# A change to a kernel

A Trainium2 kernel in raw Bass. Each change is traced through the code before it is run; then its result is given, and at the end why.

## The inputs

From the reference program:

~~~python
kernel_name = 'mk_metaformer_d1_conv_nchw256_r4_01f3b1'
~~~

The reference program's inputs, by name, type and shape:

~~~text
x: float32 [8, 64, 32, 32]
L0_conv_Wqkv: float32 [192, 64]
L0_conv_bqkv: float32 [192]
L0_conv_Wout: float32 [64, 64]
L0_conv_bout: float32 [64]
L0_ffn_Wr: float32 [64, 8]
L0_ffn_br: float32 [8]
L0_ffn_W1: float32 [8, 64, 128]
L0_ffn_b1: float32 [8, 128]
L0_ffn_W2: float32 [8, 128, 64]
L0_ffn_b2: float32 [8, 64]
L0_ffn_gamma: float32 [64]
L0_ffn_beta: float32 [64]
~~~

## The kernel

This version passes the check below. Parts that the changes do not touch are left out, as marked.

~~~python
from contextlib import ExitStack
import concourse.bass as bass
from concourse import mybir
from concourse.alu_op_type import AluOpType as ALU
F32 = mybir.dt.float32
F16 = mybir.dt.float16
BF16 = mybir.dt.bfloat16
U32 = mybir.dt.uint32
ACT = mybir.ActivationFunctionType
AX_X = mybir.AxisListType.X
P = 128
B, C, N = 8, 64, 1024
NP = B // 2
CH = N // P
G2 = 2 * CH
HALF = N // 2
HEADS = 8
D = C // HEADS
E, F = 8, 128
TOP = 2
RSQRT = 13.314428630185905
RS_A0, RS_A1, RS_A2, RS_A3 = -3.0727744284785232, 1.6324990948619877, 2.8033168883754556, 4.4108093219280375
CAPACITY = float(-(-(B * N * 5 // 4) // E))
EPS_C, EPS_T = 1e-6, 1e-5
S_U, S_W = 16.0, 64.0
# ... lines 26 to 38 left out
def build_program(nc, x_tok, x_cha, small, w12, consts, constb, out):
    with ExitStack() as ctx:
        def sb(name, shape, dt=F32):
            return ctx.enter_context(nc.sbuf_tensor(name, shape, dt))
        def sem(name):
            return ctx.enter_context(nc.semaphore(name))
# ... lines 45 to 47 left out
        w12_sb = sb("w12_sb", [P, E * F])
        XT = sb("XT", [P, NP, N])
        X = sb("X", [P, NP, N])
        T = sb("T", [P, NP, N])
        UT = sb("UT", [P, NP, CH, P + 2])
        U = sb("U", [P, NP, N])
        SQ = sb("SQ", [P, 2, N])
        UF = sb("UF", [P, NP, N])
        HI = sb("HI", [P, NP, N], F16)
        LO = sb("LO", [P, NP, N], F16)
# ... lines 58 to 64 stand in the diff
        w1hl = sb("w1hl", [P, E, 2, F], F16)
        w2c = sb("w2c", [P, E * C])
        b2c = sb("b2c", [P, E])
        bst = sb("bst", [P, NP, CH, 6])
        v1 = sb("v1", [P, NP * G2])
        rt1 = sb("rt1", [P, NP, G2])
        Gs = sb("Gs", [P, 2, 2 * (P + 2)])
        p1s = sb("p1s", [P, 2, 2, C])
# ... lines 73 to 82 left out
        RW = sb("RW", [P, 2, HALF])
        bst2 = sb("bst2", [P, NP, CH, 6])
        v2 = sb("v2", [P, NP * G2])
        nwt = sb("nwt", [P, 3, NP * G2])
# ... lines 87 to 114 stand in the diff
        c2 = sb("c2", [P, B])
        gtab = sb("gtab", [P, 1])
        mhalf = sb("mhalf", [P, 1])
        gc2 = sb("gc2", [P, 1])
        def w(name, p0=0, p1=P):
            a, b = OFF_W[name]
            return wsm[p0:p1, a:b]
        def cf(name, p0=0, p1=P):
            a, b = OFF_C[name]
            return cst[p0:p1, a:b]
# ... lines 125 to 127 left out
        def moments(i):
            src = small_bank[0][:, 0:HALF].rearrange("p (g r) -> p g r", r=32)
# ... lines 130 to 137 left out
        WQ, WK = slice(0, C), slice(C, 2 * C)
        pA = ctx.enter_context(nc.psum_tensor("pA", [P, N], F32))
        pB = ctx.enter_context(nc.psum_tensor("pB", [P, N], F32))
        pC = ctx.enter_context(nc.psum_tensor("pC", [P, N], F32))
        pS = ctx.enter_context(nc.psum_tensor("pS", [P, HALF], F32))
# ... lines 143 to 149 stand in the diff
        def pair_view(ap):
            return ap.rearrange("p (l c) -> p l c", l=2)
        ps_g = [q[:, 0:2 * G1] for q in small_bank]
        ps_p1 = [pair_view(q[:, 260:388]) for q in small_bank]
        ps_vb = [pair_view(q[:, 0:128]) for q in small_bank]
        ps_s = [pair_view(q[:, 128:256]) for q in small_bank]
        ps_aw = pB[:, 0:HALF]
        ps_b1, ps_mt, ps_cb = ps_p1, ps_vb, [q[:, 388:392] for q in small_bank]
# ... lines 158 to 172 stand in the diff
        s_xh = [[sem(f"s_xh{p}{h}") for h in range(2)] for p in range(2)]
        s_x = [sem(f"s_x{p}") for p in range(NP)]
        s_ut = [sem(f"s_ut{p}") for p in range(NP)]
# ... lines 176 to 184 stand in the diff
        def split3(engine, link, b, n, src, done):
            to = slice(b, b + n)
            link(engine.tensor_copy(R3[:, to, 0, :], src))
            engine.tensor_tensor(rd[:, to, :], src, R3[:, to, 0, :], ALU.subtract)
            link(engine.tensor_tensor(R3[:, to, 1, :], src, R3[:, to, 0, :], ALU.subtract))
            engine.tensor_tensor(R3[:, to, 2, :], rd[:, to, :], R3[:, to, 1, :], ALU.subtract).then_inc(done, 1)
        def add_residual(engine, queue, p, h):
# ... lines 192 to 194 left out
            engine.tensor_tensor(OUT[:, p, cols], V[:, p, cols], T[:, p, cols], ALU.add).then_inc(s_fin[2 * p + h], 1)
        def scale1(engine, queue, p):
            queue.wait_ge(s["pow1"], p // 2 + 1)
            for j0 in (0, CH // 2):
                j1 = j0 + CH // 2
                engine.tensor_tensor(
# ... lines 201 to 203 left out
                    .broadcast_to([P, CH // 2, 2, C]), ALU.mult).then_inc(s_ut[p], 1)
        @block.sync
        def _(sp):
            for p in range(2):
                sp.dma_start(XT[:, p, 0:HALF], x_tok[:, p, 0:HALF]).then_inc(s_xh[p][0], 16)
            sp.dma_start(wsm[:, :], small).then_inc(s_wsm, 16)
            for p in range(2, NP):
                sp.dma_start(XT[:, p, :], x_tok[:, p, :]).then_inc(s_xt[p], 16)
            for p in range(NP):
                for b in range(2):
                    for h in range(2):
                        sp.dma_start(X[h * C:(h + 1) * C, p, b * HALF:(b + 1) * HALF],
# ... lines 216 to 223 stand in the diff
            for p in range(1, NP):
                for half, src, done in ((0, HI, s["hi"]), (1, LO, s["lo"])):
# ... lines 226 to 232 stand in the diff
                        sp.dma_start(ST[half * C:(half + 1) * C, 2 * p:2 * p + 2, h * HALF:(h + 1) * HALF],
                                     src[h * C:(h + 1) * C, p, :].rearrange("c (b n) -> c b n", b=2)
                                     ).then_inc(s_st[p + 1], 16)
            for p in range(NP):
                for b in range(2):
                    if (p, b) == (NP - 1, 1):
                        for i in range(2):
                            sp.wait_ge(s_fin[2 * p + b], i + 1)
# ... lines 241 to 244 left out
                    sp.wait_ge(s_fin[2 * p + b], 1)
# ... lines 246 to 251 left out
        def _(act):
# ... lines 253 to 263 left out
            def evac_u(p):
                act.wait_ge(s["tb"], p + 1)
                nc.scalar.copy(U[:, p, :], ut[:, :]).then_inc(s["u"], 1)
            def softmax_exp(g):
                act.wait_ge(s["sms"], g + 1)
                for l in range(2):
                    last = nc.scalar.activation(Ex[:, g, l, :], sm[:, g, l, :], ACT.Exp, bias=nmx[:, g, l:l + 1],
                                                accum_out=ssum[:, g, 0, l:l + 1])
                last.then_inc(s["exs"], 1)
            def evac_b1(g):
                act.wait_ge(s["b1"], g + 1)
                nc.scalar.copy(B1s[:, g, :, :], ps_b1[g]).then_inc(s["b1s"], 1)
            def evac_mt(g):
                act.wait_ge(s["mt"], g + 1)
                nc.scalar.copy(MTs[:, 2 * g:2 * g + 2, :], ps_mt[g]).then_inc(s["mts"], 1)
            def split_w1(h):
# ... lines 280 to 287 stand in the diff
                    act.wait_ge(s["sc"], p - 1)
                nc.scalar.copy(SR[:, p % 2, :], ps_st[p][:, 0:2 * P]).then_inc(s["sr"], 1)
            def square_means():
                act.wait_ge(s["sc"], 2)
                nc.scalar.activation(msq[:, :].rearrange("p (g h) -> p g h", h=2), moments(0),
                                     ACT.Square).then_inc(s["msq"], 1)
            def square_t(p, b):
                act.wait_ge(s["t"], 2 * p + b + 1)
                cols = slice(b * HALF, (b + 1) * HALF)
                nc.scalar.activation(UF[:, p, cols], T[:, p, cols], ACT.Square).then_inc(s["sq2"], 1)
            def round_hi(p, b):
                act.wait_ge(s_uf[2 * p + b], 1)
# ... lines 300 to 336 left out
            nc.scalar.activation(UF[:, NP - 1, 0:HALF], cv[NP - 1][0], ACT.Identity,
                                 bias=cbs[:, B - 2:B - 1]).then_inc(s["cvb"], 1)
            evac_scores(1)
# ... lines 340 to 370 stand in the diff
                cols = slice(b * HALF, (b + 1) * HALF)
                nc.scalar.activation(SQ[:, 1, cols], y_ps[:, cols], ACT.Square,
                                     bias=c2[:, B - 2 + b:B - 1 + b]).then_inc(s["sq3"], 1)
            def evac_rows_last(b):
                act.wait_ge(s["row3"], NP + b)
                act.wait_ge(s["mom3"], NP - 2)
                nc.scalar.copy(RW[:, 1, b * P:(b + 1) * P], ps_last[b]).then_inc(s["rw3"], 1)
            def evac_z_last():
                act.wait_ge(s["gc"], 1)
                nc.scalar.activation(ZS[:, NP - 1, HALF:N], y_ps[:, HALF:N], ACT.Identity, bias=gc2[:, :],
                                     scale=w("gamma")).then_inc(s["zs"], 1)
# ... lines 382 to 386 left out
            def gelu(step, i):
                bias = gelu_bias(*unit(step, i))
# ... lines 389 to 391 left out
                nc.scalar.activation(H[:, step % 2, i, :], h_ps[i][:, :], ACT.Gelu, bias=bias,
                                     scale=1.0 / (S_U * S_W)).then_inc(s["gelu"], 1)
            def square_z(p):
                act.wait_ge(s["mm2"], TOP * (p + 1))
# ... lines 396 to 398 left out
                for n, b in enumerate((1, 0)):
                    if n:
                        act.wait_ge(s["zs"], 2 * p + 1)
                    cols = slice(b * HALF, (b + 1) * HALF)
                    nc.scalar.activation(SQ[:, p % 2, cols], y_ps[:, cols], ACT.Square,
                                         bias=c2[:, 2 * p + b:2 * p + b + 1]).then_inc(s["sq3"], 1)
            def evac_rows3(p):
                act.wait_ge(s["row3"], p + 1)
                if p >= 2:
# ... lines 408 to 414 stand in the diff
            gelu(1, 1)
            round_hi(1, 1)
            for b in range(2):
# ... lines 418 to 448 left out
        def _(pool):
            count = [0]
            def link(ins):
                count[0] += 1
                ins.then_inc(s["pool"], 1)
                pool.wait_ge(s["pool"], count[0])
            nc.gpsimd.memset(wz[:, :], 1.0).then_inc(s["wz"], 1)
            nc.gpsimd.memset(UT[:, :, :, 0:P + 2:P + 1], 1.0).then_inc(s["ones"], 1)
            nc.gpsimd.memset(bvbd[:, :], 0.0).then_inc(s["bvz"], 1)
            def low(p, b):
                if p == NP - 1:
                    pool.wait_ge(s["hi3"], b + 1)
                else:
                    pool.wait_ge(s["hi"], 2 * p + b + 1)
# ... lines 463 to 485 stand in the diff
                if p >= 2:
                    pool.wait_ge(s["mm2"], TOP * (p - 1))
                for k in range(TOP):
                    for b in range(2):
                        nc.gpsimd.tensor_tensor(w2g[:, p % 2, b, k, :], w2c[:, bass.ds(experts[k][b] * C, C)],
                                                wk[:, 2 * p + b, k:k + 1].broadcast_to([P, C]),
                                                ALU.mult).then_inc(s["g2"], 1)
            def root_last(b):
                pool.wait_ge(s["mh"], 1)
                pool.wait_ge(s["red3"], NP + b)
                cols = slice(b * G2 // 2, (b + 1) * G2 // 2)
                nc.gpsimd.tensor_tensor(r3[:, NP - 1, cols], v3[:, NP - 1, cols],
                                        mhalf[:, 0:1].broadcast_to([P, G2 // 2]), ALU.pow).then_inc(s["pow3"], 1)
# ... lines 499 to 505 stand in the diff
            pool.wait_ge(s["iota"], E)
            for h in range(2):
                nc.gpsimd.memset(wrbd[h * C:(h + 1) * C, 2 * E + h:2 * E + h + 1], C ** -0.5).then_inc(s["wrz"], 1)
                nc.gpsimd.memset(sqbd[h * C:(h + 1) * C, 2 * E + 2 + h:2 * E + 3 + h], 1.0).then_inc(s["wrz"], 1)
                pool.wait_ge(s["wrz"], 2 * h + 2)
            pool.wait_ge(s_ut[0], 2)
# ... lines 512 to 539 stand in the diff
            low(1, 0)
            gather_w2(1, experts)
            low(2, 0)
            low(2, 1)
# ... lines 544 to 562 left out
        def _(dve):
            count = [0]
            def link(ins, between=None):
                count[0] += 1
                ins.then_inc(s["dve"], 1)
                if between:
                    between()
                dve.wait_ge(s["dve"], count[0])
# ... lines 571 to 614 left out
                nc.vector.tensor_reduce(nmx[:, g, :], sm[:, g, :, :], AX_X, ALU.max, negate=True).then_inc(s["sms"], 1)
# ... lines 616 to 633 left out
            def turned_stats(p, b):
# ... lines 635 to 638 left out
                last.then_inc(s["bt"], 1)
            def squared_stats():
                dve.wait_ge(s["sc"], 2)
                dve.wait_ge(s["msq"], 1)
                nc.vector.tensor_tensor(square_sums(bst2, 0, 2), moments(1), msq[:, :].rearrange("p (g h) -> p g h", h=2),
                                        ALU.subtract).then_inc(s["bt"], 1)
            def rstd2():
                dve.wait_ge(s["bt"], NP + 1)
                dve.wait_ge(s["pow1"], NP // 2)
# ... lines 648 to 669 stand in the diff
                for j in range(CH):
                    last = token_stats(p, j)
            link(last)
# ... lines 673 to 693 left out
            turned_stats(2, 0)
            turned_stats(2, 1)
            turned_stats(3, 0)
# ... lines 697 to 767 stand in the diff
                                               over_e(i8_view[:, k, :]), ALU.is_equal)
            link(last)
            for k in range(TOP):
                last = nc.vector.tensor_tensor(be(hb[:, k, :]), be(hot_view[:, k, :]),
                                               w("b1T").unsqueeze(1).broadcast_to([P, B, E]), ALU.mult)
            link(last)
            for k in range(TOP):
                nc.vector.reduce_sum(b1s[:, k, :], be(hb[:, k, :]), AX_X).then_inc(s["b1d"], 1)
            dve.wait_ge(s["wkd"], 1)
            dve.wait_ge(s["b1d"], TOP)
# ... lines 778 to 792 left out
            def evac_z(p):
                dve.wait_ge(s["mm2"], TOP * (p + 1))
                for b in range(2):
# ... lines 796 to 800 left out
                    nc.vector.tensor_scalar(ZS[:, p, cols], y_ps[:, cols], c2[:, i:i + 1], w("gamma"),
                                            ALU.add, ALU.mult).then_inc(s["zs"], 1)
            def rstd3(p):
                dve.wait_ge(s["mom3"], p + 1)
                pm = moments_of(pM)
                nc.vector.tensor_scalar(by_half(v3[:, p, :]), pm[:, 0], RSQRT, RSQRT * EPS_T, ALU.mult,
                                        ALU.add).then_inc(s["red3"], 1)
                dve.wait_ge(s["red3"], p + 1)
                if p == 0:
                    dve.wait_ge(s["pow2"], 1)
                else:
                    dve.wait_ge(s["pow3"], p)
# ... lines 813 to 821 stand in the diff
                nc.vector.tensor_tensor(V[:, p, cols], ZS[:, p, cols], rb3[p][h], ALU.mult).then_inc(s["vv"], 1)
            def evac_z_first():
                dve.wait_ge(s["sq3"], 2 * NP - 1)
                nc.vector.tensor_scalar(ZS[:, NP - 1, 0:HALF], y_ps[:, 0:HALF], c2[:, B - 2:B - 1], w("gamma"),
                                        ALU.add, ALU.mult).then_inc(s["zs"], 1)
            def variance_last(b):
                dve.wait_ge(s["mom3"], NP + b)
                nc.vector.tensor_scalar(v3[:, NP - 1, b * G2 // 2:(b + 1) * G2 // 2].rearrange("p (q r) -> p q r", r=2),
                                        ps_last[b].rearrange("p (q r) -> p q r", r=32)[:, :, 0:2], 1.0, EPS_T,
                                        ALU.mult, ALU.add).then_inc(s["red3"], 1)
# ... lines 832 to 863 left out
        def _(pe):
            mm = nc.tensor.matmul
            def half(ap, b):
                return ap[b * C:(b + 1) * C]
            def gram(p):
# ... lines 869 to 883 left out
                    last = nc.tensor.transpose(ut[:, j * P:(j + 1) * P], UT[:, p, j, 1:P + 1], cf("ident"))
# ... lines 885 to 943 left out
                    last = nc.tensor.transpose(tt[:, j * P:(j + 1) * P], T[:, p, j * P:(j + 1) * P], cf("ident"))
# ... lines 945 to 967 left out
            def turn_scores(p):
# ... lines 969 to 975 left out
                    last = nc.tensor.transpose(ps_sc[p // 2][:, at:at + P], SR[:, p % 2, b * P:(b + 1) * P], cf("ident"))
                last.then_inc(s["sc"], 1)
# ... lines 978 to 982 left out
            def moment_columns(bank, n, rw, done):
                for k in range(n):
                    last = nc.tensor.transpose(bank[:, k * P:(k + 1) * P], rw[:, k * P:(k + 1) * P], cf("ident"))
                last.then_inc(done, 1)
            def turn(dst, l):
                return nc.tensor.transpose(dst, R3[:, l, :, :].rearrange("p k g -> p (k g)"), cb("identb"))
            def spread(dst, j0, n, p):
# ... lines 990 to 1021 stand in the diff
                        i = 2 * (b * CH // 2 + k) + h
# ... lines 1023 to 1036 stand in the diff
                    pe.wait_ge(s["vv"], min(2 * p + h, 2 * NP - 4))
                spread(rb3[p][h], h * CH // 2, CH // 2, p).then_inc(s["rb3"], 1)
            def centre_w1():
# ... lines 1040 to 1051 stand in the diff
                    for h in range(2):
                        last = mm(ps_w2[h][:, e * C:(e + 1) * C], half(w12_sb[:, HALF + e * F:HALF + (e + 1) * F], h),
                                  half(cf("cend"), h)[:, 0:C], start=True, stop=True)
                if part:
                    last.then_inc(s["w2p"], 1)
            def warm_up(n):
                pe.wait_ge(s["wz"], 1)
# ... lines 1059 to 1061 left out
            pe.wait_ge(s_cst, 16)
            pe.wait_ge(s_wsm, 16)
# ... lines 1064 to 1099 left out
            squares(1)
            turn_t(3, 0)
            turn_scores(0)
            turn_t(3, 1)
# ... lines 1104 to 1140 stand in the diff
                                  src[h * C:(h + 1) * C, p, b * HALF:(b + 1) * HALF],
                                  start=(n == 0), stop=(n == 2))
                last.then_inc(s["mm1"], 1)
            def residual3(p, batches=(0, 1)):
# ... lines 1145 to 1147 left out
                for b in batches:
                    if p == 0:
                        pe.wait_ge(s_uf[4 + b], 1)
# ... lines 1151 to 1188 left out
            def columns_last(b):
                pe.wait_ge(s["rw3"], NP + b)
                nc.tensor.transpose(ps_last[b], RW[:, 1, b * P:(b + 1) * P], cf("ident")).then_inc(s["mom3"], 1)
# ... lines 1192 to 1194 left out
            def spread_last(b):
                pe.wait_ge(s["pow3"], NP + b)
                for k in range(CH // 2):
                    for h in range(2):
                        i = b * G2 // 2 + 2 * k + h
                        dst = rb3[NP - 1][0][:, k * P:(k + 1) * P] if b == 0 else rb_last[k // 2][:, k % 2 * P:(k % 2 + 1) * P]
                        last = mm(half(dst, h), r3[:, NP - 1, i:i + 1].broadcast_to([P, C]), cf("ident"),
# ... lines 1202 to 1209 stand in the diff
            up(1, 1)
            residual3(0, (1,))
            down(0, 1)
# ... lines 1213 to 1257 left out
def kernel(x, L0_conv_Wqkv, L0_conv_bqkv, L0_conv_Wout, L0_conv_bout, L0_ffn_Wr, L0_ffn_br, L0_ffn_W1, L0_ffn_b1,
# ... lines 1259 to 1286 left out
    zero = np.zeros((C, C), np.float32)
# ... lines 1288 to 1313 left out
~~~

## The check

Each version is built for the chip and then run in the instruction-level simulator with its race detector on. The run must end, and the outputs must be finite and agree with the reference within bounds. A version can fail by a data race, a semaphore race, a deadlock, NaN or inf, wrong values, a read of memory that it has not written, or a refusal by the build. The simulator fills memory that was never written with NaN and refuses most reads of bytes that still belong to an earlier tile.

## Change 1, to the kernel above

~~~diff
--- before.py
+++ after.py
@@ -58,7 +58,7 @@
         ST = sb("ST", [P, B, N], F16)
         H = sb("H", [P, 2, 2, N])
         ZS, V, OUT = U, XT, XT
-        w1f = SQ[:, 0, :]
+        w1f = SQ[:, 0, 0:HALF]
         wTc = sb("wTc", [P, 3 * C])
         wvc = sb("wvc", [P, C])
         bqs = sb("bqs", [P, 1])
@@ -87,28 +87,40 @@
         r2 = sb("r2", [P, NP, G2])
         v3 = sb("v3", [P, NP, G2])
         r3 = sb("r3", [P, NP, G2])
-        rd = sb("rd", [P, 2, G2])
-        R3 = sb("R3", [P, 2, 3, G2], BF16)
-        RR = sb("RR", [3 * G2, 2, P], BF16)
+        rd = sb("rd", [P, 3, G2])
+        R3 = sb("R3", [P, 3, 3, G2], BF16)
+        RR = sb("RR", [3 * G2, 3, P], BF16)
         sw = sb("sw", [P, NP * P])
         wrbd = sb("wrbd", [P, 32])
         sqbd = sb("sqbd", [P, 32])
         msq = sb("msq", [P, 2 * G2])
         SR = sb("SR", [P, 2, 2 * P])
-        brz = sb("brz", [P, B * E])
-        ssw = sb("ssw", [P, B * E])
-        ones_m = sb("ones_m", [P, P])
-        rout = sb("rout", [P, 4, B * E])
-        rx = sb("rx", [P, 2, (E + 1) * B])
-        rsm = sb("rsm", [P, 8, B])
-        m8 = sb("m8", [P, B, 8])
-        i8 = sb("i8", [P, B, 8], U32)
-        wk = sb("wk", [P, B, TOP])
+        cendS = sb("cendS", [P, P])
+        ones = sb("ones", [B, P])
+        s8 = sb("s8", [P, B])
+        lm = sb("lm", [P, B + 1, E])
+        ls = sb("ls", [P, E])
+        nlm = sb("nlm", [B, 1])
+        ex = sb("ex", [B, E])
+        es = sb("es", [B, 1])
+        ri = sb("ri", [B, 1])
+        fe = sb("fe", [B, 2, E])
+        rout = sb("rout", [B, E])
+        ex2 = sb("ex2", [B, E])
+        es2 = sb("es2", [B, 1])
+        ri2 = sb("ri2", [B, 1])
+        m8 = sb("m8", [B, 8])
+        i8 = sb("i8", [B, 8], U32)
+        e01 = sb("e01", [B, TOP])
+        de = sb("de", [B, 1])
+        eu = sb("eu", [B, 1])
+        dn = sb("dn", [B, 1])
+        val = sb("val", [B, 2 * TOP])
+        mk = sb("mk", [B, B, 2 * TOP])
+        wk = sb("wk", [P, B, 2 * TOP])
         w1g = sb("w1g", [P, 2, TOP, 2, 2, F], F16)
         w2g = sb("w2g", [P, 2, 2, TOP, C])
         iota = sb("iota", [P, E])
-        i8f = sb("i8f", [P, TOP, B])
-        hot = sb("hot", [P, TOP, B * E])
         hb = sb("hb", [P, 3, B * E])
         b1s = sb("b1s", [P, TOP, B])
         wz = sb("wz", [P, HALF], BF16)
@@ -143,7 +155,7 @@
         pM = ctx.enter_context(nc.psum_tensor("pM", [P, HALF], F32))
         ut, tt = pA, pA
         cv = [[pC[:, 0:HALF], pC[:, HALF:N]], [pS[:, :], pB[:, HALF:N]]] * 2
-        rb = [[pB[:, HALF:N], pA[:, HALF:N]], [pS[:, :], pM[:, :]], [pC[:, 0:HALF], pC[:, HALF:N]], [pS[:, :], pM[:, :]]]
+        rb = [[pB[:, HALF:N], pB[:, 0:HALF]], [pS[:, :], pM[:, :]], [pC[:, 0:HALF], pC[:, HALF:N]], [pS[:, :], pM[:, :]]]
         h_ps, y_ps = [pA, pB], pC
         G1 = P + 2
         small_bank = [pS, pB]
@@ -158,15 +170,15 @@
         ps_w1 = [pC[:, HALF:N], pA[:, 0:HALF]]
         ps_w2 = [pC[:, 0:HALF // 2], pC[:, HALF:HALF + HALF // 2]]
         ps_st, ps_sc = [pM, pM, pM, pC], [pS, pB]
-        ps_rt2 = pA[0:3 * G2, 0:P].bitcast(BF16)
+        ps_rt2 = pS[0:3 * G2, 0:3 * P // 2].bitcast(BF16)
         ps_rt3 = [pS[0:3 * G2, 0:P // 2].bitcast(BF16)] * (NP - 1)
         rb3 = [[pS[:, :], pS[:, :]]] * (NP - 2) + [[pS[:, :], pB[:, HALF:N]], [pA[:, 0:HALF]]]
         rb_last = [pA[:, HALF:HALF + HALF // 2], pM[:, 0:HALF // 2]]
         ps_last = [pM[:, 0:P], pB[:, 0:P]]
         ps_i8, ps_hot, ps_hb = (pS[:, 0:TOP * B], pS[:, HALF // 4:HALF // 4 + TOP * B * E],
                                 pS[:, HALF // 2:HALF // 2 + 2 * B * E])
-        ps_lg = pM[:, 0:B * E]
-        px = [pB[:, i * B * E:(i + 1) * B * E] for i in range(3)]
+        ps_lq, ps_bc = pM[:, 2 * P:2 * P + B * E], pM[:, 3 * P:3 * P + 2 * TOP * B]
+        ps_lg, ps_load = [pM[0:B, 3 * P - (i + 1) * E:3 * P - i * E] for i in range(2)]
         s_cst, s_cstb, s_wsm, s_w1, s_w2 = sem("s_cst"), sem("s_cstb"), sem("s_wsm"), sem("s_w1"), sem("s_w2")
         s_uf = [sem(f"s_uf{i}") for i in range(B)]
         s_xt = [sem(f"s_xt{p}") for p in range(NP)]
@@ -176,9 +188,9 @@
         s_fin = [sem(f"s_fin{i}") for i in range(2 * NP)]
         s_st = [sem(f"s_st{p}") for p in range(NP + 1)]
         s_out = [sem(f"s_out{p}") for p in range(NP)]
-        names = ("ones wz iota onesm brz wrz wrd w1f wcp wcv bvz bvd gram gs tb u p1 p1s s_ps sms exs a_sb b1 b1s mt mts "
+        names = ("ones wz iota ones8 s8 cs zero wrz wrd w1f wcp wcv bvz bvd gram gs tb u p1 p1s s_ps sms exs a_sb b1 b1s mt mts "
                  "cbs conv t mh gc cvb t3 sq2 sqz msq st sr w1p w1h w1l w2p w2v pow1 tt bt sc red2 pow2 rb hi hi3 lo lo11 lg rexp1 rexp2 "
-                 "s2 rt2 rr2 ssw half_tanh rx1 rx2 rx3 wkd top w1g_first w1g "
+                 "s2 rt2 rr2 scs lq ls nlm ri load rout m8 rexp3 de mk bc lo01 w1l0 wkd top w1g "
                  "g2 b1d c2d mm1 gelu mm2 zs sq3 row3 rw3 mom3 red3 pow3 s3 rt3 rr3 rb3 vv tbeta dve pool").split()
         s = {n: sem("s_" + n) for n in names}
         block = ctx.enter_context(nc.Block())
@@ -216,8 +228,8 @@
                                      x_cha[b * C:(b + 1) * C, p, h * HALF:(h + 1) * HALF]).then_inc(s_x[p], 16)
             for b in range(2):
                 cols = slice(b * HALF, (b + 1) * HALF)
-                for half, src, done in ((0, HI, s["hi"]), (1, LO, s["lo"])):
-                    sp.wait_ge(done, b + 1)
+                for half, src, done in ((0, HI, s["hi"]), (1, LO, s["lo"] if b == 0 else s["lo01"])):
+                    sp.wait_ge(done, 1 if half else b + 1)
                     for h in range(2):
                         sp.dma_start(ST[half * C:(half + 1) * C, b, h * HALF:(h + 1) * HALF],
                                      src[h * C:(h + 1) * C, 0, cols]).then_inc(s_st[b], 16)
@@ -226,7 +238,7 @@
                     if (p, half) == (NP - 1, 0):
                         sp.wait_ge(s["hi3"], 2)
                     else:
-                        sp.wait_ge(done, 2 * p + 2 - half)
+                        sp.wait_ge(done, 2 * p if half else 2 * p + 2)
                     if half:
                         sp.wait_ge(s["lo11"], 1)
                     for h in range(2):
@@ -280,8 +292,15 @@
                 act.wait_ge(s["w1p"], h + 1)
                 src = ps_w1[h].rearrange("p (e f) -> p e f", f=F)
                 e = slice(h * E // 2, (h + 1) * E // 2)
-                nc.scalar.mul(w1hl[:, e, 0, :], src, S_W).then_inc(s["w1h"], 1)
-                nc.scalar.mul(w1f[:, h * HALF:(h + 1) * HALF], ps_w1[h], S_W).then_inc(s["w1f"], 1)
+                nc.scalar.copy(w1hl[:, e, 0, :], src).then_inc(s["w1h"], 1)
+                if h:
+                    nc.scalar.copy(w1f, ps_w1[h]).then_inc(s["w1f"], 1)
+            def copy_scores(g):
+                act.wait_ge(s["sc"], 2 * g + 2)
+                if g == 0:
+                    act.wait_ge(s["bt"], NP + 1)
+                nc.scalar.copy(sw[:, 2 * g * P:2 * (g + 1) * P].rearrange("p (j r) -> p j r", r=2 * E),
+                               ps_sc[g][:, 0:4 * P].rearrange("p (j r) -> p j r", r=32)[:, :, 0:2 * E]).then_inc(s["scs"], 1)
             def evac_scores(p):
                 act.wait_ge(s["st"], p + 1)
                 if p >= 2:
@@ -340,31 +359,29 @@
             square_means()
             evac_scores(2)
             evac_scores(3)
+            nc.scalar.mul(ps_lq, cf("ident")[:, 0:B * E], 0.0).then_inc(s["zero"], 1)
+            copy_scores(0)
             split_w1(0)
+            copy_scores(1)
             split_w1(1)
+            act.wait_ge(s["nlm"], 1)
+            nc.scalar.activation(ex[:, :], ps_lg, ACT.Exp, bias=nlm[:, :], accum_out=es[:, :]).then_inc(s["rexp1"], 1)
             round_hi(0, 0)
-            act.wait_ge(s["rx1"], 1)
-            nc.scalar.activation(px[0], rout[:, 1, :], ACT.Exp).then_inc(s["rexp1"], 1)
             act.wait_ge(s["rt2"], 1)
-            nc.scalar.copy(RR[:, :, :], ps_rt2.rearrange("p (k n) -> p k n", k=2)).then_inc(s["rr2"], 1)
+            nc.scalar.copy(RR[:, :, :], ps_rt2.rearrange("p (k n) -> p k n", k=3)).then_inc(s["rr2"], 1)
             round_hi(0, 1)
-            act.wait_ge(s["w2p"], 1)
-            for h in range(2):
-                nc.scalar.copy(w2c[:, h * HALF // 2:(h + 1) * HALF // 2], ps_w2[h]).then_inc(s["w2v"], 1)
+            act.wait_ge(s["rout"], 1)
+            nc.scalar.activation(ex2[:, :], rout[:, :], ACT.Exp, accum_out=es2[:, :]).then_inc(s["rexp2"], 1)
+            act.wait_ge(s["m8"], 1)
+            nc.scalar.activation(e01[:, :], m8[:, 0:TOP], ACT.Exp).then_inc(s["rexp2"], 1)
+            act.wait_ge(s["top"], 1)
+            first = {(0, 0): nc.scalar.value_load(i8[0:1, 0:1], min_val=0, max_val=E - 1)}
+            act.wait_ge(s["de"], 1)
+            nc.scalar.activation(eu[:, :], de[:, :], ACT.Exp, scale=ri2[:, :]).then_inc(s["rexp3"], 1)
             nc.scalar.activation(gtab[:, :], w("bout"), ACT.Gelu)
-            act.wait_ge(s["top"], 1)
-            first = {(0, 0): nc.scalar.value_load(i8[0:1, 0, 0:1], min_val=0, max_val=E - 1)}
-            act.wait_ge(s["w1h"], 2)
-            act.wait_ge(s["w1l"], 2)
-            nc.scalar.copy(w1g[:, 0, 0, 0, :, :], w1hl[:, bass.ds(first[0, 0], 1), :, :]).then_inc(s["w1g_first"], 1)
-            act.wait_ge(s["rx2"], 1)
-            nc.scalar.activation(rx[:, 1, :], rx[:, 0, :], ACT.Tanh, scale=0.5).then_inc(s["rexp2"], 1)
-            def half_tanh():
-                act.wait_ge(s["rx3"], 1)
-                nc.scalar.activation(rsm[:, 7, :], rsm[:, 6, :], ACT.Tanh, scale=0.5).then_inc(s["half_tanh"], 1)
             def first_expert(k, b):
                 if (k, b) not in first:
-                    first[k, b] = nc.scalar.value_load(i8[0:1, b, k:k + 1], min_val=0, max_val=E - 1)
+                    first[k, b] = nc.scalar.value_load(i8[b:b + 1, k:k + 1], min_val=0, max_val=E - 1)
                 return first[k, b]
             def square_last(b):
                 act.wait_ge(s["mm2"], TOP * NP - 1 + b)
@@ -408,7 +425,6 @@
                     act.wait_ge(s["mom3"], p - 1)
                 nc.scalar.copy(RW[:, p % 2, 0:HALF // 2], pM[:, 0:HALF // 2]).then_inc(s["rw3"], 1)
             gelu(0, 0)
-            half_tanh()
             gelu(0, 1)
             gelu(1, 0)
             round_hi(1, 0)
@@ -463,23 +479,24 @@
                 cols = slice(b * HALF, (b + 1) * HALF)
                 nc.gpsimd.tensor_tensor(LO[:, p, cols], UF[:, p, cols], HI[:, p, cols],
                                         ALU.subtract).then_inc(s["lo"], 1)
-            def low_w1(h):
-                pool.wait_ge(s["w1f"], h + 1)
-                e = slice(h * E // 2, (h + 1) * E // 2)
-                nc.gpsimd.tensor_tensor(w1hl[:, e, 1, :],
-                                        w1f[:, h * HALF:(h + 1) * HALF].rearrange("p (e f) -> p e f", f=F),
-                                        w1hl[:, e, 0, :], ALU.subtract).then_inc(s["w1l"], 1)
+            def low_w1():
+                pool.wait_ge(s["w1f"], 1)
+                nc.gpsimd.tensor_tensor(w1hl[:, E // 2:E, 1, :], w1f.rearrange("p (e f) -> p e f", f=F),
+                                        w1hl[:, E // 2:E, 0, :], ALU.subtract).then_inc(s["w1l"], 1)
             def load_expert(p, k, b):
-                return nc.gpsimd.value_load(i8[0:1, 2 * p + b, k:k + 1], min_val=0, max_val=E - 1)
+                return nc.gpsimd.value_load(i8[2 * p + b:2 * p + b + 1, k:k + 1], min_val=0, max_val=E - 1)
             def gather_w1(p, k, b, expert):
                 if p >= 2:
                     pool.wait_ge(s["mm1"], 2 * TOP * (p - 1))
                 nc.gpsimd.tensor_copy(w1g[:, p % 2, k, b, :, :], w1hl[:, bass.ds(expert, 1), :, :]).then_inc(s["w1g"], 1)
             def load_experts(p):
-                pool.wait_ge(s["top"], min(p + 1, 3))
-                experts = [[load_expert(p, k, b) for b in range(2)] for k in range(TOP)]
+                experts = [[0, 0] for k in range(TOP)]
+                if p:
+                    experts = [[load_expert(p, k, b) for b in range(2)] for k in range(TOP)]
                 for k in range(TOP):
                     for b in range(2):
+                        if p == 0:
+                            experts[k][b] = load_expert(p, k, b)
                         gather_w1(p, k, b, experts[k][b])
                 return experts
             def gather_w2(p, experts):
@@ -499,7 +516,7 @@
             nc.gpsimd.memset(wrbd[:, :], 0.0).then_inc(s["sqz"], 1)
             nc.gpsimd.memset(sqbd[:, :], 0.0).then_inc(s["sqz"], 1)
             nc.gpsimd.memset(mhalf[:, :], -0.5).then_inc(s["mh"], 1)
-            nc.gpsimd.memset(ones_m[:, :], 1.0 / (S_U * N)).then_inc(s["onesm"], 1)
+            nc.gpsimd.memset(ones[:, :], 1.0).then_inc(s["ones8"], 1)
             for e in range(E):
                 nc.gpsimd.memset(iota[:, e:e + 1], float(e)).then_inc(s["iota"], 1)
             pool.wait_ge(s["sqz"], 2)
@@ -512,28 +529,26 @@
             pool.wait_ge(s_xh[1][0], 16)
             pool.wait_ge(s_xh[1][1], 16)
             scale1(nc.gpsimd, pool, 1)
+            pool.wait_ge(s_cst, 16)
+            nc.gpsimd.tensor_scalar(cendS[:, :], cf("cend"), S_W, None, ALU.mult).then_inc(s["cs"], 1)
             pool.wait_ge(s_wsm, 16)
-            nc.gpsimd.tensor_copy(brz[:, :].rearrange("p (b e) -> p b e", e=E),
-                                  w("br").unsqueeze(1).broadcast_to([P, B, E])).then_inc(s["brz"], 1)
+            link(nc.gpsimd.tensor_scalar(lm[:, B, :], w("br"), 0.25, None, ALU.mult))
+            link(nc.gpsimd.tensor_tensor(s8[:, :], cf("ident")[:, 0:B], cf("ident")[:, 32:32 + B], ALU.add))
+            link(nc.gpsimd.tensor_tensor(s8[:, :], s8[:, :], cf("ident")[:, 64:64 + B], ALU.add))
+            nc.gpsimd.tensor_tensor(s8[:, :], s8[:, :], cf("ident")[:, 96:96 + B], ALU.add).then_inc(s["s8"], 1)
             pool.wait_ge(s["cvb"], 1)
             pool.wait_ge(s_x[NP - 1], 64)
             nc.gpsimd.tensor_tensor(T[:, NP - 1, 0:HALF], UF[:, NP - 1, 0:HALF], X[:, NP - 1, 0:HALF],
                                     ALU.add).then_inc(s["t3"], 1)
             pool.wait_ge(s["pow2"], 1)
-            split3(nc.gpsimd, link, 0, 2, r2[:, 1:NP:2, :], s["s2"])
-            low_w1(0)
-            low_w1(1)
+            split3(nc.gpsimd, link, 0, NP - 1, r2[:, 1:NP, :], s["s2"])
+            low_w1()
             low(0, 0)
-            low(0, 1)
             pool.wait_ge(s["top"], 1)
-            pool.wait_ge(s["w1h"], 2)
-            pool.wait_ge(s["w1l"], 2)
+            pool.wait_ge(s["w1l"], 1)
+            pool.wait_ge(s["w1l0"], 1)
+            experts = load_experts(0)
             pool.wait_ge(s["w2v"], 2)
-            experts = [[0, 0], [0, 0]]
-            for k, b in ((0, 1), (1, 0), (1, 1)):
-                experts[k][b] = load_expert(0, k, b)
-                gather_w1(0, k, b, experts[k][b])
-            experts[0][0] = load_expert(0, 0, 0)
             pool.wait_ge(s["wkd"], 1)
             gather_w2(0, experts)
             experts = load_experts(1)
@@ -648,22 +663,9 @@
                 link(nc.vector.tensor_scalar(v2[:, :].rearrange("p (k h) -> p k h", h=2), square_sums(bst2, 0, NP),
                                              RSQRT / (C * S_U ** 2), RSQRT * EPS_T / S_U ** 2, ALU.mult, ALU.add))
                 rsqrt(v2[:, :], NP * G2, r2[:, :, :].rearrange("p n k -> p (n k)"), s["pow2"])
-            def weigh_scores(g):
-                dve.wait_ge(s["sc"], 2 * g + 2)
-                dve.wait_ge(s["pow2"], 1)
-                src = ps_sc[g][:, 0:4 * P].rearrange("p (j r) -> p j r", r=32)[:, :, 0:2 * E]
-                link(nc.vector.tensor_tensor(
-                    sw[:, 2 * g * P:2 * (g + 1) * P].rearrange("p (j h e) -> p j h e", h=2, e=E),
-                    src.rearrange("p j (h e) -> p j h e", h=2),
-                    r2[:, 2 * g:2 * g + 2, :].rearrange("p n (j h) -> p (n j) h", h=2).unsqueeze(3)
-                    .broadcast_to([P, 2 * CH, 2, E]), ALU.mult))
-            def sum_scores(g):
-                return nc.vector.reduce_sum(ssw[:, 4 * g * E:4 * (g + 1) * E].rearrange("p (b e) -> p b e", e=E),
-                                            sw[:, 2 * g * P:2 * (g + 1) * P].rearrange("p (b k e) -> p b e k", b=4, e=E),
-                                            AX_X)
             def normal2(p, b):
                 i = 2 * p + b
-                dve.wait_ge(s["rb"], i + 1)
+                dve.wait_ge(s["rb"], 2 * (0, 2, 1, 3)[p] + b + 1)
                 cols = slice(b * HALF, (b + 1) * HALF)
                 nc.vector.tensor_tensor(UF[:, p, cols], T[:, p, cols], rb[p][b], ALU.mult).then_inc(s_uf[i], 1)
             for p in range(2):
@@ -697,71 +699,67 @@
             turned_stats(3, 1)
             squared_stats()
             rstd2()
-            weigh_scores(0)
-            weigh_scores(1)
-            for g in range(2):
-                last = sum_scores(g)
-            last.then_inc(s["ssw"], 1)
+            dve.wait_ge(s["w1h"], 1)
+            nc.vector.tensor_tensor(w1hl[:, 0:E // 2, 1, :], ps_w1[0].rearrange("p (e f) -> p e f", f=F),
+                                    w1hl[:, 0:E // 2, 0, :], ALU.subtract).then_inc(s["w1l0"], 1)
+            dve.wait_ge(s["lq"], 1)
+            dve.wait_ge(s["s8"], 1)
+            link(nc.vector.scalar_tensor_tensor(out=lm[:, 0:B, :], in0=ps_lq.rearrange("p (b e) -> p b e", e=E),
+                                                scalar=1.0 / (S_U * N),
+                                                in1=s8[:, :].unsqueeze(2).broadcast_to([P, B, E]),
+                                                op0=ALU.mult, op1=ALU.mult))
+            nc.vector.reduce_sum(ls[:, :], lm[:, :, :].rearrange("p b e -> p e b"), AX_X).then_inc(s["ls"], 1)
             normal2(0, 0)
+            dve.wait_ge(s["lg"], 1)
+            nc.vector.tensor_reduce(nlm[:, :], ps_lg, AX_X, ALU.max, negate=True).then_inc(s["nlm"], 1)
+            dve.wait_ge(s["rexp1"], 1)
+            nc.vector.reciprocal(ri[:, :], es[:, :]).then_inc(s["ri"], 1)
+            normal2(0, 1)
+            dve.wait_ge(s["load"], 1)
+            dve.wait_ge(s["ri"], 1)
+            link(nc.vector.reciprocal(fe[:, 0, :], ps_load))
+            link(nc.vector.tensor_scalar(fe[:, 1, :], fe[:, 0, :], CAPACITY / N, 1.0, ALU.mult, ALU.min))
+            nc.vector.scalar_tensor_tensor(out=rout[:, :], in0=ex[:, :], scalar=ri[:, :], in1=fe[:, 1, :],
+                                           op0=ALU.mult, op1=ALU.mult).then_inc(s["rout"], 1)
+            dve.wait_ge(s["rout"], 1)
+            nc.vector.max(m8[:, :], rout[:, :]).then_inc(s["m8"], 1)
+            dve.wait_ge(s["m8"], 1)
+            nc.vector.max_index(i8[:, :], m8[:, :], rout[:, :]).then_inc(s["top"], 1)
+            dve.wait_ge(s["rexp2"], 2)
+            nc.vector.reciprocal(ri2[:, :], es2[:, :])
+            nc.vector.tensor_tensor(de[:, :], e01[:, 1:2], e01[:, 0:1], ALU.subtract).then_inc(s["de"], 1)
+            dve.wait_ge(s["w2p"], 1)
+            for h in range(2):
+                nc.vector.tensor_copy(w2c[:, h * HALF // 2:(h + 1) * HALF // 2], ps_w2[h]).then_inc(s["w2v"], 1)
+            dve.wait_ge(s["top"], 1)
+            nc.vector.tensor_copy(val[:, TOP:2 * TOP], i8[:, 0:TOP])
+            dve.wait_ge(s["rexp3"], 1)
+            link(nc.vector.tensor_scalar(dn[:, :], eu[:, :], 1.0, None, ALU.add))
+            link(nc.vector.reciprocal(val[:, 0:1], dn[:, :]))
+            link(nc.vector.tensor_tensor(val[:, 1:2], val[:, 0:1], eu[:, :], ALU.mult))
+            nc.vector.tensor_tensor(mk[:, :, :], val[:, :].unsqueeze(1).broadcast_to([B, B, 2 * TOP]),
+                                    s8[0:B, :].unsqueeze(2).broadcast_to([B, B, 2 * TOP]), ALU.mult).then_inc(s["mk"], 1)
+            dve.wait_ge(s["hi"], 2)
+            nc.vector.tensor_tensor(LO[:, 0, HALF:N], UF[:, 0, HALF:N], HI[:, 0, HALF:N],
+                                    ALU.subtract).then_inc(s["lo01"], 1)
+            dve.wait_ge(s["bc"], 1)
+            nc.vector.tensor_copy(wk[:, :, :], ps_bc.rearrange("p (b k) -> p b k", b=B)).then_inc(s["wkd"], 1)
+            normal2(1, 0)
+            normal2(2, 0)
+            normal2(1, 1)
+            normal2(2, 1)
             def be(ap):
                 return ap.rearrange("p (b e) -> p b e", e=E)
             def over_e(ap):
                 return ap.unsqueeze(2).broadcast_to([P, B, E])
-            dve.wait_ge(s["lg"], 1)
-            link(nc.vector.tensor_reduce(rsm[:, 0, :], be(ps_lg), AX_X, ALU.max))
-            nc.vector.tensor_tensor(be(rout[:, 1, :]), be(ps_lg), over_e(rsm[:, 0, :]),
-                                    ALU.subtract).then_inc(s["rx1"], 1)
-            normal2(0, 1)
-            dve.wait_ge(s["rexp1"], 1)
-            link(nc.vector.reduce_sum(rsm[:, 1, :], be(px[0]), AX_X))
-            link(nc.vector.reciprocal(rsm[:, 2, :], rsm[:, 1, :]))
-            link(nc.vector.tensor_tensor(be(px[1]), be(px[0]), over_e(rsm[:, 2, :]), ALU.mult))
-            link(nc.vector.reduce_sum(rsm[:, 3, :], px[1].rearrange("p (b e) -> p e b", e=E), AX_X))
-            link(nc.vector.reciprocal(px[2][:, 0:B], rsm[:, 3, :]))
-            link(nc.vector.tensor_scalar(rsm[:, 5, :], px[2][:, 0:B], CAPACITY / N, 1.0, ALU.mult, ALU.min))
-            link(nc.vector.tensor_tensor(be(rout[:, 3, :]), be(px[1]),
-                                         rsm[:, 5, :].unsqueeze(1).broadcast_to([P, B, E]), ALU.mult))
-            def largest(i):
-                return nc.vector.max(m8[:, i, :], rout[:, 3, i * E:(i + 1) * E])
-            def indices(i):
-                return nc.vector.max_index(i8[:, i, :], m8[:, i, :], rout[:, 3, i * E:(i + 1) * E])
-            largest(0)
-            link(largest(1), lambda: (largest(2), largest(3)))
-            indices(0)
-            indices(1).then_inc(s["top"], 1)
-            for i in range(4, B):
-                last = largest(i)
-            link(last)
-            nc.vector.tensor_tensor(rx[:, 0, B * E:], m8[:, :, 1], m8[:, :, 0], ALU.subtract)
-            nc.vector.tensor_tensor(be(rx[:, 0, 0:B * E]), be(rout[:, 3, :]),
-                                    m8[:, :, 0:1].broadcast_to([P, B, E]), ALU.subtract).then_inc(s["rx2"], 1)
-            normal2(2, 0)
-            dve.wait_ge(s["rexp2"], 1)
-            link(nc.vector.tensor_scalar(rx[:, 0, :], rx[:, 1, :], -1.0, 1.0, ALU.mult, ALU.add))
-            link(nc.vector.reciprocal(rx[:, 1, :], rx[:, 0, :]))
-            link(nc.vector.reduce_sum(rsm[:, 0, :], be(rx[:, 1, 0:B * E]), AX_X))
-            link(nc.vector.tensor_scalar(rsm[:, 1, :], rsm[:, 0, :], E / 2.0, None, ALU.subtract))
-            link(nc.vector.reciprocal(rsm[:, 2, :], rsm[:, 1, :]))
-            nc.vector.scalar_tensor_tensor(out=rsm[:, 6, :], in0=rx[:, 1, B * E:], scalar=1.0, in1=rsm[:, 2, :],
-                                           op0=ALU.subtract, op1=ALU.mult).then_inc(s["rx3"], 1)
-            normal2(2, 1)
-            dve.wait_ge(s["half_tanh"], 1)
-            nc.vector.tensor_scalar(wk[:, :, 0], rsm[:, 7, :], -0.5, 0.5, ALU.mult, ALU.add)
-            nc.vector.tensor_scalar(wk[:, :, 1], rsm[:, 7, :], 0.5, 0.5, ALU.mult, ALU.add).then_inc(s["wkd"], 1)
-            indices(2)
-            indices(3).then_inc(s["top"], 1)
-            for b in range(2):
-                normal2(1, b)
-            for i in range(4, B):
-                last = indices(i)
-            last.then_inc(s["top"], 1)
-            dve.wait_ge(s["top"], 3)
             dve.wait_ge(s["iota"], E)
+            dve.wait_ge(s["wkd"], 1)
+            dve.wait_ge(s_uf[2], 1)
             i8_view = ps_i8.rearrange("p (k b) -> p k b", k=TOP)
             hot_view = ps_hot.rearrange("p (k n) -> p k n", k=TOP)
             hb_view = ps_hb.rearrange("p (k n) -> p k n", k=2)
             for k in range(TOP):
-                last = nc.vector.tensor_copy(i8_view[:, k, :], i8[:, :, k])
+                last = nc.vector.tensor_copy(i8_view[:, k, :], wk[:, :, TOP + k])
             link(last)
             for k in range(TOP):
                 last = nc.vector.tensor_tensor(be(hot_view[:, k, :]), iota[:, :].unsqueeze(1).broadcast_to([P, B, E]),
@@ -813,9 +811,7 @@
                 rsqrt(v3[:, p, :], G2, r3[:, p, :], s["pow3"])
             def rows3(p):
                 dve.wait_ge(s["rt3"], p + 1)
-                if p >= 2:
-                    dve.wait_ge(s["rb3"], 2 * (p - 1))
-                nc.vector.tensor_copy(RR[:, p % 2, :], ps_rt3[p]).then_inc(s["rr3"], 1)
+                nc.vector.tensor_copy(RR[:, p, :], ps_rt3[p]).then_inc(s["rr3"], 1)
             def scale_z(p, h):
                 dve.wait_ge(s["rb3"], 2 * p + h + 1)
                 cols = slice(h * HALF, (h + 1) * HALF)
@@ -990,32 +986,32 @@
                 for k in range(n):
                     j = j0 + k
                     last = mm(dst[:, k * P:(k + 1) * P], cb("sel")[0:3 * G2, j * P:(j + 1) * P],
-                              RR[:, p % 2, :], start=True, stop=True)
+                              RR[:, p, :], start=True, stop=True)
                 return last
             def turn2():
                 pe.wait_ge(s_cstb, 16)
                 pe.wait_ge(s["s2"], 1)
-                pe.wait_ge(s["w1f"], 2)
-                for i in range(2):
+                pe.wait_ge(s["scs"], 2)
+                for i in range(NP - 1):
                     last = turn(ps_rt2[:, i * P:(i + 1) * P], i)
                 last.then_inc(s["rt2"], 1)
             def spread2(p, b):
                 pe.wait_ge(s["pow2"], 1)
-                if p % 2:
-                    pe.wait_ge(s["rr2"], 1)
                 if p == 0:
                     pe.wait_ge(s["t"], 2 * NP - 1)
                     pe.wait_ge(s["bt"], NP + 1)
-                elif p == 1:
-                    pe.wait_ge(s["lg"], 1)
-                    pe.wait_ge(s["rx1"], 1)
+                    pe.wait_ge(s["scs"], 2)
+                else:
+                    pe.wait_ge(s["rr2"], 1)
+                if p == 1:
+                    pe.wait_ge(s["bc" if b == 0 else "wkd"], 1)
                 elif p == 2:
                     pe.wait_ge(s["w2v"], 2)
-                else:
+                elif p == 3:
                     pe.wait_ge(s["c2d"], 1)
                     pe.wait_ge(s_uf[2 + b], 1)
-                if p % 2:
-                    spread(rb[p][b], b * CH // 2, CH // 2, p // 2).then_inc(s["rb"], 1)
+                if p:
+                    spread(rb[p][b], b * CH // 2, CH // 2, p - 1).then_inc(s["rb"], 1)
                     return
                 for k in range(CH // 2):
                     for h in range(2):
@@ -1023,14 +1019,28 @@
                         last = mm(half(rb[p][b][:, k * P:(k + 1) * P], h), r2[:, p, i:i + 1].broadcast_to([P, C]),
                                   cf("ident"), start=True, stop=True)
                 last.then_inc(s["rb"], 1)
-            def bias_logits():
-                pe.wait_ge(s["brz"], 1)
-                pe.wait_ge(s["sr"], NP)
-                mm(ps_lg, cf("ident"), brz[:, :], start=True, stop=False)
+            def sum_scores():
+                pe.wait_ge(s["zero"], 1)
+                pe.wait_ge(s["scs"], 2)
+                pe.wait_ge(s["pow2"], 1)
+                rt = r2[:, :, :].rearrange("p n (b j) -> p (n b) j", b=2)
+                for h in range(2):
+                    for q in range(4):
+                        last = mm(ps_lq[32 * q:32 * q + B, :].rearrange("p (b e) -> p b e", e=E), rt[:, :, 2 * q + h],
+                                  sw[:, :].rearrange("p (b q c) -> p b q c", b=B, q=4)[:, :, q, h * E:(h + 1) * E],
+                                  start=(h == 0), stop=(h == 1))
+                last.then_inc(s["lq"], 1)
             def logits():
-                pe.wait_ge(s["ssw"], 1)
-                pe.wait_ge(s["onesm"], 1)
-                mm(ps_lg, ones_m[:, :], ssw[:, :], start=False, stop=True).then_inc(s["lg"], 1)
+                pe.wait_ge(s["s8"], 1)
+                pe.wait_ge(s["ls"], 1)
+                mm(ps_lg, s8[:, :], ls[:, :], start=True, stop=True).then_inc(s["lg"], 1)
+            def loads():
+                pe.wait_ge(s["ri"], 1)
+                mm(ps_load, ri[:, :].broadcast_to([B, B]), ex[:, :], start=True, stop=True).then_inc(s["load"], 1)
+            def choice():
+                pe.wait_ge(s["ones8"], 1)
+                pe.wait_ge(s["mk"], 1)
+                mm(ps_bc, ones[:, :], mk[:, :, :].rearrange("p b k -> p (b k)"), start=True, stop=True).then_inc(s["bc"], 1)
             def spread3(p, h):
                 pe.wait_ge(s["rr3"], p + 1)
                 if 2 * p + h >= 1:
@@ -1040,12 +1050,13 @@
                 pe.wait_ge(s_w1, 32)
                 pe.wait_ge(s["t"], 2 * NP - 2)
                 pe.wait_ge(s["bt"], 3)
+                pe.wait_ge(s["cs"], 1)
                 for h in range(2):
-                    mm(ps_w1[h], half(cf("cend"), h), half(w12_sb[:, 0:HALF], h), start=True,
+                    mm(ps_w1[h], half(cendS[:, :], h), half(w12_sb[:, 0:HALF], h), start=True,
                        stop=True).then_inc(s["w1p"], 1)
             def centre_w2(part):
                 pe.wait_ge(s_w2, 32)
-                pe.wait_ge(s["w1f"], 2)
+                pe.wait_ge(s["w1l0"], 1)
                 pe.wait_ge(s["t"], 2 * NP - 2)
                 pe.wait_ge(s["sr"], NP)
                 for e in range(part * E // 4, (part + 1) * E // 4):
@@ -1104,37 +1115,34 @@
             turn_scores(1)
             scores(2)
             scores(3)
+            centre_w1()
             turn_scores(2)
             turn_scores(3)
-            centre_w1()
-            bias_logits()
+            sum_scores()
             spread2(0, 0)
+            logits()
             spread2(0, 1)
-            logits()
             turn2()
+            loads()
             for i in range(2):
                 centre_w2(i)
             for b in range(2):
-                spread2(1, b)
-            for b in range(2):
                 spread2(2, b)
-            pe.wait_ge(s["w1h"], 2)
-            pe.wait_ge(s["w1l"], 2)
+            pe.wait_ge(s["w1f"], 1)
             def up(step, i):
                 p, k, b = unit(step, i)
-                if (step, b) == (0, 0):
-                    pe.wait_ge(s["w1g_first"], 1)
-                else:
-                    pe.wait_ge(s["w1g"], 2 * (TOP * p + k) + b)
+                pe.wait_ge(s["w1g"], 2 * (TOP * p + k) + b + 1)
                 if step >= 1:
                     pe.wait_ge(s["gelu"], 2 * (step - 1) + i + 1)
                 for n, (a, src, done) in enumerate(((0, HI, s["hi"]), (1, HI, s["hi"]), (0, LO, s["lo"]))):
                     if (k, p, b, n) == (0, 1, 1, 2):
                         pe.wait_ge(s["lo11"], 1)
+                    elif (k, p, b, n) == (0, 0, 1, 2):
+                        pe.wait_ge(s["lo01"], 1)
                     elif (p, n) == (NP - 1, 0):
                         pe.wait_ge(s["hi3"], b + 1)
                     elif k == 0 and n != 1:
-                        pe.wait_ge(done, 2 * p + b + 1 - (n == 2 and p >= 2))
+                        pe.wait_ge(done, 2 * p + b + 1 - ((p >= 1) + (p >= 2) if n == 2 else 0))
                     for h in range(2):
                         last = mm(h_ps[i][:, h * HALF:(h + 1) * HALF],
                                   w1g[h * C:(h + 1) * C, p % 2, k, b, a, :],
@@ -1202,8 +1210,11 @@
                                   start=True, stop=True)
                     if k == 3 or (b and k == 1):
                         last.then_inc(s["rb3"], 1)
-            for b in range(2):
-                up(0, b)
+            up(0, 0)
+            choice()
+            up(0, 1)
+            for b in range(2):
+                spread2(1, b)
             up(1, 0)
             residual3(0, (0,))
             down(0, 0)
~~~

### Trace

1. Hunks in order.
 - `w1f` shrinks to `SQ[:, 0, 0:HALF]`.
 - `rd`, `R3`, `RR` get 3 slots. Router tiles now live on 8 partitions, and `wk` becomes [P,8,4].
 - `rb[0][1]` moves from pA to pB's lower bank. `ps_rt2` moves to pS. `ps_lq`, `ps_bc`, `ps_lg` and `ps_load` sit in pM.
 - Semaphore names change. SP waits use `lo01` and a new `lo` count.
 - ACT: `split_w1` no longer scales, `copy_scores` and a zero write into `ps_lq` appear, and three exponentials replace the tanh chain.
 - Pool: `cendS`, `s8`, `lm[:, B]`, a three-pair `split3`, one `low_w1`, and all gathers.
 - DVE: new router, `w2c` copies, LO(0,1), new `rb` counts, and `RR[:, p, :]` in `rows3`.
 - PE: `sum_scores`, `logits`, `loads`, `choice`, a reordered `spread2`, and new `up` waits.

2. Space. Removed bytes per partition include ones_m 512, rout 1024, rx 576 and hot 512, about 4 KiB in all. Added are cendS 512, ones 512, RR +256, lm 288, mk 128 and small ones, under 3 KiB. SBUF use falls. The new name string has 100 semaphores, and the separate ones bring it to roughly 150.

3. Does the raw score copy match `sum_scores`? `copy_scores(g)` writes 256 columns as 16 groups of 16 from 16 groups of 32 in `ps_sc[g]`. `sw` viewed as (b q c) is 8*4*16 = 512. Old code used eight (j,h) chunks per batch. For q=3, h=1 the lhsT is `rt[:, :, 7]`, [128,8], and the rhs is `[:, :, 3, 8:16]`, [128,8,8], the same chunk 7. The output `ps_lq[96:104]` is [8,64]. The batch diagonal holds the wanted sum.

4. Are the accumulation bits safe? Order is h=0 with q=0..3 and start, then h=1 without. The Trainium skill's PSUM page says a first matmul clears its bank in the quadrants it writes, so q=1 leaves quadrant 0 alone. h=1 then adds. Column starts 0/32/64/96 are legal tile positions.

5. DVE reads all 128 partitions of `ps_lq`, yet the `sum_scores` matmuls write only rows 32q..32q+7. Who wrote the rest? `nc.scalar.mul(ps_lq, cf("ident")[:, 0:B * E], 0.0)` does, and PE waits `zero` first. A start clears bits and not data, so the zeros stay finite. The write follows evac_scores(2), the last printed reader of pM's scores.

6. `s8` is the sum of identity columns at 0, 32, 64, 96: one at row 32q+b. Each dependent step is linked, and the last increments `s8`. `lm[:, B]` is br*0.25, linked earlier. DVE waits `s8` before the STT and the reduction, and `logits` waits `s8` and `ls`. Four rows sum to score/(S_U*N) + br, equal to the old logits. The STT has one PSUM input.

7. Router arithmetic. nlm is minus the max; ex and es come from ACT; ri = 1/es. `loads` has K=8, M=8, giving sum over b of ri*ex, the load per expert. `fe` is linked twice. rout = ex*ri*min(1, CAP/N/load), as before. The old tanh identities reduce to 1/(1+exp(p1-p0)). The new code has eu = exp((e1-e0)/es2), val0 = 1/(1+eu), val1 = val0*eu. Same values. `ri2` has no increment, but the later `de` has one and DVE is a FIFO; the dependent reader is ACT behind `de`. `rexp2` at 2 covers both exponentials.

8. Broadcast: mk[b,b',k] = val[b,k]*s8[b,b'], summed by `ones` into [128,32]. Index columns written by `val[:, TOP:2 * TOP]` precede three linked instructions. `wk[:, :, TOP + k]` holds exact small integers for `is_equal`. `gather_w2` reads columns 0 and 1, inside the new shape.

9. pM bank conflicts: `logits` follows `ls`. `loads` follows `ri`, after DVE's max and ACT's exp. `choice` follows `mk`, after the read of `ps_load`. spread2(1,1) follows `wkd`, after the read of `ps_bc`. Columns 256:320, 368:376, 376:384, 384:416 are disjoint.

10. pS and pB: `copy_scores(0)` waits `bt` 5, that is four turned_stats plus squared_stats, so DVE and ACT reads of pS do not meet. `turn2` waits `scs` 2 before writing pS, and 192 fp32 columns give 384 bf16, three transposes of 128. spread2(1,0) waits `rr2`. spread2(0,1) into pB's low bank waits `scs` 2. up(0,1) overwrites both pB banks; its first wait, `hi` 2, follows s_uf[1], after both normal2(0,*).

11. pA and pC: up(0,0) into pA waits `w1f`, ACT's last read of `ps_w1[1]`. `centre_w2` waits `w1l0`, DVE's read of `ps_w1[0]`, itself after `w1h` 1. spread2(2) into pC waits `w2v` 2. `residual3(0)` waits s_uf[4+b].

12. W1 halves: scale moves into `cendS`, [128,128], awaited through `cs`. ACT writes hi for both halves, DVE writes lo for experts 0..3, Pool for 4..7. The gather waits `w1l` 1 and `w1l0` 1; the second hi half is written before the `w1f` copy on in-order ACT, and Pool waited on `w1f`. Nothing is unwritten.

13. Counts. `lo` is now (0,0)=1, (1,0)=2, (2,0)=3, (2,1)=4, (3,0)=5, (3,1)=6. `up` gives p=0:1, p=1,b=0: 3-1=2, p=2: 5-2=3 and 4, p=3: 5 and 6. SP waits 2p: 2, 4, 6. (0,1) goes through `lo01`, (1,1) through `lo11`. `w1g` waits 2*(2p+k)+b+1: 1,2,3,4, all from Pool. `rb` issue order is pairs 0,2,1,3: pair 2 waits 3 and 4, pair 1 waits 5 and 6, pair 3 waits 7 and 8.

14. `RR` slots: pairs 1..3 map to p-1 = 0..2, matching r2[:, 1:4]. Layer three uses p = 0..2. The removed `rb3` wait guarded slot reuse that no longer occurs. Could rows3(0) overwrite slot 0 under spread2(1)? It waits `rt3`, from a PE transpose; by the skill's TensorE page matmuls complete in program order, and spread2(1) is issued before up(1,0).

15. Deadlock. PE: centre_w1 needs `cs`, which Pool issues before its `cvb` wait. sum_scores needs `zero` and `scs`; ACT reaches `zero` after evac_scores(3) and `scs` 2 after turn_scores(3). spread2(0,0), then logits needs `ls`; DVE waits only `w1h` 1 and `lq` before it. turn2 needs `s2`, from Pool after `pow2`. loads needs `ri`, DVE after normal2(0,0) and ACT's exp. ACT's `rt2` wait comes after that exp. up(0,0) needs `w1g` 1: `top` and `lo` 1, both before any up. choice needs `mk`, whose `w2p` is earlier on PE. up(0,1) needs `lo01`, whose `hi` 2 needs `rt2`, already passed. DVE's `bc` wait follows `lo01`. No cycle appears.

16. `value_load` from i8 on partitions 0..7 stays in the [8,8] tile, after the single `top`. No printed wait asks `top` for more than 1 or `w1l` for more than 1. Lines 396-398, 382-386 and 778-792 are left out; they may wait or read `wk`, and nothing printed contradicts them.

17. Weighing. No fault was found. The riskiest access is DVE's full-height read of `ps_lq` over rows no `sum_scores` matmul names; `pe.wait_ge(s["zero"], 1)` and the ACT zero write close it. The remaining doubt is in the unprinted lines and the many merged orders. The forecast is a pass.

Verdict before the run: it passes the check (chance of passing: 82 in 100).

### Result

The version passed the check. It also gave the right result on a Trainium2 chip.

## Why change 1 passed

A near version failed with a data race:

~~~text
PsumBankConflict: PSUM bank conflict (core 0): DVE READ(pM) and the earlier PE WRITE(pM) both use PSUM bank 7, partitions 0-31, and nothing orders them: the earlier instruction is PE instruction #224 and engine DVE is only synchronized with PE instructions through #215.
Prior Instruction I-1589 :  PE Matmult wait:S[s_s8]>=1 out=[dt.float32@pM_set+376:[[512, 8], [1, 8]]] in=[dt.float32@wsm_set+408:[[421, 8], [1, 8]], dt.float32@cst_set:[[480, 8], [1, 8]]] start_tensor_calc=True stop_tensor_calc=False tile_size=(32, 32) tile_position=(0, 0) 
[cut]
~~~

From that version to this one:

~~~diff
--- before.py
+++ after.py
@@ -99,5 +99,5 @@
         ones = sb("ones", [B, P])
         s8 = sb("s8", [P, B])
-        lm = sb("lm", [P, B, E])
+        lm = sb("lm", [P, B + 1, E])
         ls = sb("ls", [P, E])
         nlm = sb("nlm", [B, 1])
@@ -532,4 +532,6 @@
             pool.wait_ge(s_cst, 16)
             nc.gpsimd.tensor_scalar(cendS[:, :], cf("cend"), S_W, None, ALU.mult).then_inc(s["cs"], 1)
+            pool.wait_ge(s_wsm, 16)
+            link(nc.gpsimd.tensor_scalar(lm[:, B, :], w("br"), 0.25, None, ALU.mult))
             link(nc.gpsimd.tensor_tensor(s8[:, :], cf("ident")[:, 0:B], cf("ident")[:, 32:32 + B], ALU.add))
             link(nc.gpsimd.tensor_tensor(s8[:, :], s8[:, :], cf("ident")[:, 64:64 + B], ALU.add))
@@ -703,5 +705,5 @@
             dve.wait_ge(s["lq"], 1)
             dve.wait_ge(s["s8"], 1)
-            link(nc.vector.scalar_tensor_tensor(out=lm[:, :, :], in0=ps_lq.rearrange("p (b e) -> p b e", e=E),
+            link(nc.vector.scalar_tensor_tensor(out=lm[:, 0:B, :], in0=ps_lq.rearrange("p (b e) -> p b e", e=E),
                                                 scalar=1.0 / (S_U * N),
                                                 in1=s8[:, :].unsqueeze(2).broadcast_to([P, B, E]),
@@ -753,4 +755,5 @@
             dve.wait_ge(s["iota"], E)
             dve.wait_ge(s["wkd"], 1)
+            dve.wait_ge(s_uf[2], 1)
             i8_view = ps_i8.rearrange("p (k b) -> p k b", k=TOP)
             hot_view = ps_hot.rearrange("p (k n) -> p k n", k=TOP)
@@ -1030,7 +1033,6 @@
             def logits():
                 pe.wait_ge(s["s8"], 1)
-                mm(ps_lg, cf("ident")[0:B, 0:B], w("br", 0, B), start=True, stop=False)
                 pe.wait_ge(s["ls"], 1)
-                mm(ps_lg, s8[:, :], ls[:, :], start=False, stop=True).then_inc(s["lg"], 1)
+                mm(ps_lg, s8[:, :], ls[:, :], start=True, stop=True).then_inc(s["lg"], 1)
             def loads():
                 pe.wait_ge(s["ri"], 1)
~~~

All the router results share bank pM: `ps_lq` at columns 256:320, `ps_load` at 368:376, `ps_lg` at 376:384 and `ps_bc` at 384:416. Disjoint columns do not help. By the skill's PSUM page, two engines in one bank and one 32-partition quadrant collide whatever the columns.

The tight place is the DVE read of `ps_lq` next to the first write of `ps_lg`. In this version `logits()` holds one matmul, behind `pe.wait_ge(s["ls"], 1)`. `ls` is raised by the `reduce_sum` that follows the linked `scalar_tensor_tensor`, so that read is over.

The near version issued `mm(ps_lg, cf("ident")[0:B, 0:B], w("br", 0, B), start=True, stop=False)` after `s8` alone. The message prints that matmul: `wait:S[s_s8]>=1`, output `pM_set+376`, inputs from `wsm_set` and `cst_set`. It names a DVE READ(pM) in bank 7, partitions 0-31, ordered only after PE #215, while the write is #224. The cut message does not print the DVE instruction; it is likely the `ps_lq` read.

Here the bias enters as `lm[:, B, :]`, 0.25 of `br` on each of the four rows that `s8` sums, so no early write into pM remains.

The trace in hindsight. The forecast was right. Step 9 closes the case with "`logits` follows `ls`", and step 6 shows that the bias arrives through `lm`. Step 17 ranks the rows of `ps_lq` that no `sum_scores` matmul writes as riskiest; the near run broke on the bank shared with `ps_lg`.

Step 10, "its first wait, `hi` 2", is false: `up(0, 1)` first waits for `w1g` at 2, and `hi` 2 comes next, still before any matmul. Step 15, "DVE waits only `w1h` 1 and `lq` before it", is false: `s8` at 1 is awaited too, which Pool raises before its `cvb` wait, so no cycle follows.

Step 16 rests on left-out lines; the pass settles that doubt for the simulator, and the chip run gave the right result.

To carry over. When several small results are packed into one PSUM bank, check each matmul into it, an early bias or start matmul above all, for a wait on the last other-engine read of that bank and quadrant, whatever the columns.
